# A change to a kernel

A Trainium2 kernel in Tile. Each change is traced through the code before it is run; then its result is given, and at the end why.

## The inputs

From the reference program:

~~~python
kernel_name = 'mk_prb_d1_jaxref_r4_db5d02'
~~~

The reference program's inputs, by name, type and shape:

~~~text
L0_attn_x: float32 [2, 2048, 256]
L0_attn_time_decay: float32 [256]
L0_attn_time_mix_k: float32 [1, 1, 256]
L0_attn_time_mix_v: float32 [1, 1, 256]
L0_attn_time_mix_r: float32 [1, 1, 256]
L0_attn_Wk: float32 [256, 256]
L0_attn_Wv: float32 [256, 256]
L0_attn_Wr: float32 [256, 256]
L0_attn_Wo: float32 [256, 256]
L0_attn_ln_g: float32 [256]
L0_attn_ln_b: float32 [256]
L0_ffn_W1: float32 [8, 256, 1024]
L0_ffn_b1: float32 [8, 1024]
L0_ffn_W2: float32 [8, 1024, 256]
L0_ffn_b2: float32 [8, 256]
L0_ffn_Wr: float32 [256, 8]
L0_ffn_br: float32 [8]
~~~

## The kernel

This version passes the check below. Parts that the changes do not touch are left out, as marked.

~~~python
from contextlib import ExitStack
import concourse.bass as bass
import concourse.tile as tile
from concourse import mybir
from concourse.bass import ts
from concourse.masks import make_identity
from concourse._compat import with_exitstack
F32 = mybir.dt.float32
BF16 = mybir.dt.bfloat16
F16 = mybir.dt.float16
I32 = mybir.dt.int32
AF = mybir.ActivationFunctionType
ALU = mybir.AluOpType
AX = mybir.AxisListType
PSUM = bass.MemoryType.PSUM
DRAM = bass.MemoryType.DRAM
SP = mybir.EngineType.SP
LN_EPS = 1e-5
DEN_EPS = 1e-8
FLT_MAX = 3.4028234663852886e38
@with_exitstack
def rwkv_moe_block(
    ctx: ExitStack,
    tc: tile.TileContext,
    x: bass.AP,
    time_decay: bass.AP,
    time_mix_k: bass.AP,
    time_mix_v: bass.AP,
    time_mix_r: bass.AP,
    wkT: bass.AP,
    wvT: bass.AP,
    wrT: bass.AP,
    woT: bass.AP,
    ln_g: bass.AP,
    ln_b: bass.AP,
    w1: bass.AP,
    b1: bass.AP,
    w2: bass.AP,
    b2: bass.AP,
    w_router: bass.AP,
    b_router: bass.AP,
    out: bass.AP,
):
    nc = tc.nc
    P = 128
    B, T, C = x.shape
    E, _, H = w1.shape
    K = 2
    NC = C // P
    NH = H // P
    TB = 512
    NS = TB // P
    NTOK = B * T
    NB = NTOK // TB
    BPS = T // TB
    NT = NTOK // P
    NTRI, NHALF, NPAIR, NRARE = 5, 2, 27, 11
    NWHOLE = NTRI - NHALF
    HP = P // 2
    U0 = 3 * NTRI
    NU = U0 + 2 * NPAIR + NRARE
    W3 = NPAIR + NRARE
    NW = W3 + NTRI
    NFULL = -((P * (3 * NTRI) + (E - 1) * (2 * P - 1) - K * NTOK) // (2 * P))
    assert (E, NT) == (8, 32)
    ROW = C + 4
    HT = NT // 2
    EW = 32
# ... lines 69 to 72 left out
    const = ctx.enter_context(tc.tile_pool(name="const", bufs=1))
    dram = ctx.enter_context(tc.tile_pool(name="dram", bufs=1, space=DRAM))
    small = ctx.enter_context(tc.tile_pool(name="small", bufs=2))
    w1_own = ctx.enter_context(tc.tile_pool(name="w1_own", bufs=1))
    kvr_pool = ctx.enter_context(tc.tile_pool(name="kvr", bufs=NB // 2))
    ps_h = ctx.enter_context(tc.tile_pool(name="ps_h", bufs=2, space=PSUM))
    ps_y = ctx.enter_context(tc.tile_pool(name="ps_y", bufs=2, space=PSUM))
    ps_a = ctx.enter_context(tc.tile_pool(name="ps_a", bufs=2, space=PSUM))
    ps_t = ctx.enter_context(tc.tile_pool(name="ps_t", bufs=2, space=PSUM))
    table = dram.tile([NTOK, ROW], F32, name="table")
    acc = dram.tile([NTOK + 3 * P, C], F32, name="acc")
    rare = dram.tile([NTOK + P, C], F32, name="rare")
# ... lines 85 to 87 left out
    mixes = projecting.enter_context(tc.tile_pool(name="mixes", bufs=6))
    routing = ctx.enter_context(ExitStack())
    xa_pool = routing.enter_context(tc.tile_pool(name="xa", bufs=1))
    rout = routing.enter_context(tc.tile_pool(name="rout", bufs=1))
    fronts = routing.enter_context(ExitStack())
    rpool = fronts.enter_context(tc.tile_pool(name="rpool", bufs=2, side="right"))
    order = ctx.enter_context(tc.manual_schedule())
    xts = []
    def load_x(b):
        t = rpool.tile([P, NS, C], F32, tag="x", bufs=NB - 1, name=f"x_{b}")
        if b:
            nc.sync.dma_start(t, x_t[:, ts(b, NS), :])
        else:
            for i in range(NS):
                (nc.sync, nc.scalar)[i % 2].dma_start(t[:, i, :], x_t[:, i, :])
        xts.append(t)
    load_x(0)
    br_bc = const.tile([P, E], F32, name="br_bc")
    nc.vector.memset(br_bc, 0.0)
    NV = 6
    rows = rpool.tile([NV * NC, P], F32, bufs=1, name="rows")
    b1_rows = rpool.tile([E * NH, P], F32, bufs=1, name="b1_rows")
# ... lines 110 to 119 left out
    def load_w():
        nm, src = next(sources)
        t = const.tile([P, NC, C], F32, name=nm)
        nc.sync.dma_start(t, src.rearrange("(c p) o -> p c o", p=P))
        attn_w.append(t)
# ... lines 125 to 128 left out
    early = rpool.tile([P, 1], F32, bufs=1, name="early")
# ... lines 130 to 134 left out
    wr_sb = const.tile([P, NC, EW], F32, name="wr_sb")
    nc.gpsimd.memset(wr_sb, 0.0)
    nc.sync.dma_start(wr_sb[:, :, 0:E], w_router.rearrange("(c p) e -> p c e", p=P))
    nc.sync.dma_start(br_bc, b_router.rearrange("(a e) -> a e", a=1).to_broadcast([P, E]))
# ... lines 139 to 142 left out
    ident = const.tile([P, P], F32, name="ident")
    make_identity(nc, ident)
    idle = rpool.tile([P, TB], BF16, bufs=1, name="idle")
    nc.vector.memset(idle, 0.0)
    xaTs = [None] * NB
    xaTs[0] = xa_pool.tile([P, NC, TB + 1], F32, name="xaT_0")
    nc.gpsimd.memset(xaTs[0][:, :, 0:1], 0.0)
    power = rout.tile([P, HT], F32, name="power")
    nc.vector.memset(power, -0.5)
    place = rout.tile([P, 2], F32, name="place")
    nc.gpsimd.iota(
        place, [[NPAIR, 2]], base=0, channel_multiplier=1, allow_small_or_imprecise_dtypes=True
    )
    CH = 8
    def ramp(nm, n):
        t = rout.tile([P, n, 2], F16, name=nm)
        nc.gpsimd.iota(
            t, [[1, n], [0, 2]], base=0, channel_multiplier=0,
            allow_small_or_imprecise_dtypes=True,
        )
        return t
    lo_iota, hi_iota = ramp("lo_iota", P), ramp("hi_iota", NU)
    at_pair = rout.tile([P, 1], F32, name="at_pair")
    at_unit = place[:, 1:2]
    wlim = rout.tile([P, 2 * E], F32, name="wlim")
    nc.vector.memset(wlim, 1.0)
    nc.vector.memset(wlim[:, E - 1 : E], float(1 - E))
    offs = rout.tile([P, 2], F32, name="offs")
    nc.vector.memset(offs, 0.0)
    held = rout.tile([P, 4, 2 * E], F32, name="held")
    nc.vector.memset(held, 0.0)
    prio = rout.tile([P, NT, E], F32, name="prio")
    for e in range(E):
        nc.vector.memset(prio[:, :, e : e + 1], float(E - e))
    den_eps = const.tile([P, 1], F32, name="den_eps")
    nc.vector.memset(den_eps, DEN_EPS)
    ones = const.tile([P, P], BF16, name="ones")
    nc.vector.memset(ones, 1.0)
    restart = rout.tile([P, E, NT], F32, name="restart")
    nc.vector.memset(restart, 1.0)
    nc.vector.memset(restart[:, :, 0:1], 0.0)
    restart5 = rout.tile([P, 5, E], F32, name="restart5")
    nc.vector.memset(restart5, 1.0)
    nc.vector.memset(restart5[:, :, 0:1], 0.0)
    rr_all = rout.tile([P, NT], F32, name="rr_all")
    ve_all = rout.tile([P, NT], F32, name="ve_all")
    rw = rout.tile([P, NT, ROW - C], F32, name="rw")
    sd2 = rw[:, :, 3]
    sps = [ps_y.tile([P, HT, EW], F32, tag="py", name=f"sp{h}") for h in range(2)]
    rrs, mrrs = [None] * NB, [None] * NB
    def mk(nm, shape):
        return rpool.tile(shape, F32, bufs=1, name=nm)
    NORMED = (0, 1, 4, 5, 6, 7)
    def stats(b):
        st, mv = mk(f"st_{b}", [P, NS, 6]), mk(f"mv_{b}", [P, NS, 2])
        mean, var = mv[:, :, 0], mv[:, :, 1]
        at = ts(b, NS)
        rrs[b] = rr_all[:, at]
        w, mrr = mk(f"w_{b}", [P, NS]), None
        for half in ((0, 1), (2, 3)) if b == 0 else (range(NS),):
            for i in half:
                nc.vector.bn_stats(st[:, i, :], xts[b][:, i, :])
            for i in half:
                nc.vector.bn_aggr(mv[:, i, :], st[:, i, :])
            g = slice(half[0], half[-1] + 1)
            nc.gpsimd.tensor_scalar(
                w[:, g], var[:, g], 1.0 + LN_EPS, LN_EPS * LN_EPS, ALU.mult, ALU.add
            )
            nc.gpsimd.tensor_tensor(rrs[b][:, g], w[:, g], power[:, g], ALU.pow)
        if b not in NORMED:
            less_mean, mrr = mk(f"less_mean_{b}", [P, NS]), mk(f"mrr_{b}", [P, NS])
            nc.gpsimd.tensor_scalar(less_mean, mean, -1.0, 0.0, ALU.mult, ALU.add)
            nc.gpsimd.tensor_tensor(mrr, less_mean, rrs[b], ALU.mult)
        nc.gpsimd.tensor_scalar(ve_all[:, at], var, LN_EPS, 0.0, ALU.add, ALU.add)
        mrrs[b] = (mean, mrr)
    def divisors(half):
        at = slice(half * HT, (half + 1) * HT)
        nc.gpsimd.tensor_tensor(rs[:, at], ve_all[:, at], power, ALU.pow)
    def undivided():
        inv_rr = rt("inv_rr", (P, NT))
        nc.vector.reciprocal(inv_rr, rr_all)
        nc.vector.tensor_tensor(sd2, rs, inv_rr, ALU.mult)
    x2s = [None] * NB
    def normed(b):
        xt = xts[b]
        mean, mrr = mrrs[b]
        x2 = x2s[b] = rpool.tile([P, NS, C], F32, tag="x2", bufs=3, name=f"x2_{b}")
# ... lines 230 to 240 left out
    def follow(b):
        if b > 0 and b % BPS:
            nc.gpsimd.tensor_copy(xaTs[b][:, :, 0:1], xaTs[b - 1][:, :, TB : TB + 1])
        elif b > 0:
            nc.gpsimd.memset(xaTs[b][:, :, 0:1], 0.0)
    x2Ts = [None] * NB
    def turned(b):
        x2 = x2s[b]
        x2T = x2Ts[b] = rpool.tile([P, NC, TB], F32, tag="x2T", name=f"x2T_{b}")
        if b:
            xaTs[b] = xa_pool.tile([P, NC, TB + 1], F32, name=f"xaT_{b}")
        xaT = xaTs[b]
        tps = []
        if b == 0:
            m = mixes.tile([P, NC, TB], F32, tag="mix", name="mix0_0")
            nc.vector.tensor_tensor(m[:, :, 0], vecs(5), vecs(1), ALU.mult)
            blends[0].append(m)
        for c in range(NC):
            tp = ps_t.tile([P, TB], F32, tag="pt", name=f"tp_{b}_{c}")
# ... lines 260 to 284 left out
    def turned_on():
        for c in range(NC):
            nc.vector.tensor_copy(x2Ts[0][:, c, :], first_tps[c])
    blends = [[] for _ in range(NB)]
    s8s = [None] * NB
    def scored(b):
        p8 = ps_a.tile([P, P], F32, tag="pa", name=f"p8_{b}")
        for c in range(NC):
            for t in range(NS):
                nc.tensor.matmul(
                    p8[t * EW : (t + 1) * EW, :], wr_sb[:, c, :], x2Ts[b][:, c, ts(t, P)],
                    start=(c == 0), stop=(c == NC - 1), skip_group_check=True,
                    tile_position=(0, t * EW),
                )
        s8s[b] = rpool.tile([P, P], F32, tag="s8", name=f"s8_{b}")
        nc.scalar.copy(s8s[b], p8)
    def routed(b):
        i = b * NS % HT
        sp = sps[b * NS // HT][:, i : i + NS, :]
        nc.tensor.transpose(sp.rearrange("p t e -> p (t e)"), s8s[b], ident)
    BY_DX = (1, 2)
    ahead = []
    def parts(b, i):
        m = mixes.tile([P, NC, TB], F32, tag="mix", name=f"mix{i}_{b}")
        for c in range(NC):
            nc.scalar.activation(
                m[:, c, :], xaTs[b][:, c, 0:TB], AF.Copy, scale=unmixed[:, i, c : c + 1]
            )
            if c == NC - 1:
                ahead.append(m)
            yield
    def weighted(b, i):
        for _ in parts(b, i):
            pass
    def preparer():
        for b in range(max(BY_DX) + 1, NB):
            for i in range(3):
                yield from parts(b, i)
    preparing = preparer()
    def blender():
        for b in range(NB):
            now, last = xaTs[b][:, :, 1 : TB + 1], xaTs[b][:, :, 0:TB]
            if b in BY_DX:
                dx = rpool.tile([P, NC, TB], F32, tag="dx", bufs=1, name=f"dx_{b}")
                nc.vector.tensor_tensor(dx, now, last, ALU.subtract)
            for i in range(3) if b else (1, 2):
                if b in BY_DX:
                    m = mixes.tile([P, NC, TB], F32, tag="mix", name=f"mix{i}_{b}")
# ... lines 333 to 346 left out
    def mix(n):
        for _ in range(n):
            next(blending)
    kvr = [None] * NB
    NFIRST, WITHOUT = 9, (16, 17)
    def pieces():
        done = 0
        for b in range(NB):
            pool = kvr_pool if b < NB // 2 else kvr_late
            kvr[b] = pool.tile([P, 3, NC, TB], F32, tag="kvr", name=f"kvr_{b}")
            for i, (w, f, sign) in enumerate(
                ((wk_sb, AF.Exp, 1.0), (wv_sb, AF.Copy, 1.0), (wrr_sb, AF.Exp, -1.0))
            ):
                for o in range(NC):
                    m = blends[b][i]
                    p = ps_a.tile([P, TB], F32, tag="pa", name=f"p{i}_{b}_{o}")
# ... lines 363 to 372 left out
    def some(n):
        for _ in range(n):
            next(projected)
    def rt(nm, shape=(P, NT, E), dtype=F32, tag=None):
        return rout.tile(list(shape), dtype, tag=tag or nm, name=nm)
# ... lines 378 to 381 left out
    hot = rt("hot", (P, NT, E), BF16)
    def bt(ap, n=NT):
        return ap.unsqueeze(2).to_broadcast([P, n, E])
    def be(ap):
        return ap.unsqueeze(2).to_broadcast([P, E, NT])
    def first_best(s, m, top, h):
        nc.vector.tensor_reduce(m, s, AX.X, ALU.max)
        nc.vector.tensor_tensor(cand, s, bt(m), ALU.is_equal)
        nc.vector.tensor_tensor(cand, cand, prio, ALU.mult)
        nc.vector.tensor_reduce(top, cand, AX.X, ALU.max)
        nc.vector.tensor_tensor(h, cand, bt(top), ALU.is_equal)
# ... lines 393 to 410 left out
    warm = ps_h.tile([P, TB], F32, tag="ph", name="warm")
    def keep_warm(n):
        for _ in range(n):
            nc.tensor.matmul(warm, idle[:, 0:P], idle, start=True, stop=True)
    keep_warm(13)
    stats(0)
    normed(0)
    colp = ps_t.tile([P, NV * NC], F32, tag="pt", name="colp")
    nc.tensor.transpose(colp, rows, ident[: NV * NC, : NV * NC])
    cols = const.tile([P, NV * NC], F32, name="cols")
    nc.scalar.copy(cols, colp)
    b1_cols = const.tile([P, E * NH], F32, name="b1_cols")
    b1cols = dram.tile([E, P, NH], F32, name="b1cols")
    def vecs(i):
        return cols[:, i * NC : (i + 1) * NC]
    def vec(i, c):
        return cols[:, i * NC + c : i * NC + c + 1]
    td = const.tile([P, NC], F32, name="td")
    unmixed = const.tile([P, 3, NC], F32, name="unmixed")
# ... lines 430 to 432 left out
    first_by = const.tile([P, 2, NC], F32, name="first_by")
    nc.vector.tensor_tensor(first_by[:, 0, :], vecs(4), vecs(1), ALU.mult)
    nc.vector.tensor_tensor(first_by[:, 1, :], vecs(4), unmixed[:, 0, :], ALU.mult)
    turned(0)
    stats(1)
    upper = const.tile([P, P], BF16, name="upper")
    nc.gpsimd.memset(upper, 1.0)
    nc.gpsimd.affine_select(
        out=upper, in_=upper, compare_op=ALU.is_gt, fill=0.0, base=0,
        pattern=[[1, P]], channel_multiplier=-1,
    )
    token = rout.tile([P, NT], F16, name="token")
    for i in range(2):
        nc.gpsimd.iota(
            token[:, i * HT : (i + 1) * HT], [[P, HT]], base=(-NTOK // 2, 1)[i],
            channel_multiplier=1, allow_small_or_imprecise_dtypes=True,
        )
    rest_row = rout.tile([P, NU], F32, name="rest_row")
    at = 0
    for n, size in ((NTRI, 3), (NPAIR, 2), (NRARE, 1)):
        nc.gpsimd.iota(
            rest_row[:, at : at + n * size].rearrange("p (a b) -> p a b", b=size),
            [[0, n], [P, size]],
            base=NTOK, channel_multiplier=1, allow_small_or_imprecise_dtypes=True,
        )
        at += n * size
    less = rout.tile([P, NU], F32, name="less")
    nc.gpsimd.tensor_scalar(less, rest_row, float(-NTOK // 2), 0.0, ALU.add, ALU.add)
    zero = rpool.tile([P, C], F32, bufs=1, name="zero")
    nc.gpsimd.memset(zero, 0.0)
    keep_warm(2)
    some(2)
# ... lines 465 to 468 left out
    some(2)
    turned(1)
    follow(1)
    nc.scalar.activation(td, vecs(0), AF.Exp)
# ... lines 473 to 480 left out
    mix(1)
    turned(2)
    follow(2)
    some(1)
# ... lines 485 to 536 left out
    b1p = ps_t.tile([P, E * NH], F32, tag="pt", name="b1p")
# ... lines 538 to 548 left out
    kvr_late = ctx.enter_context(tc.tile_pool(name="kvr_late", bufs=NB // 2, side="right"))
    some(6)
    pre = ps_t.tile([P, 2, E * NT], F32, tag="pt", name="pre")
    hot_e = hot.rearrange("p t e -> p e t")
    for i, m in ((1, ones), (0, upper)):
        nc.tensor.matmul(
            pre[:, i, :].rearrange("p (e t) -> p e t", e=E), m, hot_e, start=True, stop=True
        )
    diff = rt("diff", (P, NT))
    nc.gpsimd.tensor_tensor(diff, m2, m1, ALU.subtract)
    e2 = rt("e2", (P, NT))
    nc.scalar.activation(e2, diff, AF.Exp)
    tot = rt("tot", (P, NT))
    nc.gpsimd.tensor_scalar(tot, e2, 1.0, 0.0, ALU.add, ALU.add)
    mix(3)
    some(4)
# ... lines 565 to 572 left out
    rank_flat = rank.rearrange("p e t -> p (e t)")
    nc.vector.tensor_tensor(rank_flat, cum_flat, pre[:, 1, :], ALU.subtract)
    nc.vector.tensor_scalar(ni[:, 1, :], ni[:, 0, :], 8, None, ALU.logical_shift_right)
    nc.vector.tensor_scalar(ni[:, 2, :], ni[:, 0, :], 2 * P - 1, None, ALU.bitwise_and)
    nc.vector.tensor_tensor(rank_flat, rank_flat, pre[:, 0, :], ALU.add)
    vv, rem = rt("vv", (P, E)), rt("rem", (P, E))
    nc.vector.tensor_copy(rem, ni[:, 2, :])
    nc.vector.tensor_copy(vv, ni[:, 1, :])
    fhs = rt("fhs", (P, 5, E))
    over, odd = rt("over", (P, E)), rt("odd", (P, E))
    nc.vector.tensor_scalar(over, rem, float(P + 1), None, ALU.is_ge)
    g1 = rt("g1", (P, NT))
    nc.vector.scalar_tensor_tensor(odd, rem, 1.0, over, ALU.is_ge, ALU.subtract)
    nc.vector.reciprocal(g1, tot)
    wish, short, upto = rt("wish", (P, E)), rt("short", (P, E)), rt("upto", (P, 3, E))
    nc.vector.scalar_tensor_tensor(wish, vv, 1.0, odd, ALU.is_ge, ALU.mult)
    pr = rt("pr", (P, E))
    nc.vector.tensor_tensor(pr, vv, over, ALU.add)
    nc.vector.scalar_tensor_tensor(short, rem, float(HP), wish, ALU.is_le, ALU.mult)
    three = rt("three", (P, E))
    nc.vector.scalar_tensor_tensor(three, odd, -64.0, pr, ALU.mult, ALU.add)
    first = restart5[:, 0, :]
    nc.vector.tensor_tensor_scan(upto[:, 0, :], first, short, 0.0, ALU.mult, ALU.add)
    nc.vector.tensor_scalar(three, three, 3.0, None, ALU.is_ge)
    own_h, own_w = rt("own_h", (P, E)), rt("own_w", (P, E))
    nc.vector.scalar_tensor_tensor(
        own_h, upto[:, 0, :], float(NHALF), short, ALU.is_le, ALU.mult
    )
    nc.vector.tensor_tensor_scan(upto[:, 2, :], first, three, 0.0, ALU.mult, ALU.add)
    used = rt("used", (P, 2))
    nc.vector.tensor_scalar(
        used[:, 0:1], upto[:, 0, E - 1 : E], float(NHALF), -1.0, ALU.min, ALU.mult
    )
    nc.vector.tensor_tensor(wish, wish, own_h, ALU.subtract)
    nc.vector.tensor_tensor(fhs[:, 2, :], odd, own_h, ALU.subtract)
    nc.vector.tensor_tensor_scan(upto[:, 1, :], first, wish, 0.0, ALU.mult, ALU.add)
    nc.vector.tensor_tensor(pr, pr, own_h, ALU.subtract)
    nc.vector.tensor_scalar(
        used[:, 1:2], upto[:, 1, E - 1 : E], float(NWHOLE), -1.0, ALU.min, ALU.mult
    )
    nc.vector.scalar_tensor_tensor(
        own_w, upto[:, 1, :], float(NWHOLE), wish, ALU.is_le, ALU.mult
    )
    lim3 = rt("lim3", (P, 3))
    nc.vector.tensor_scalar(
        lim3[:, 0:1], used[:, 1:2], float(2 - NWHOLE), None, ALU.is_ge
    )
    nc.vector.tensor_tensor(fhs[:, 2, :], fhs[:, 2, :], own_w, ALU.subtract)
    nc.vector.tensor_tensor(pr, pr, own_w, ALU.subtract)
    nc.vector.tensor_scalar(
        lim3[:, 1:2], used[:, 1:2], lim3[:, 0:1], float(NWHOLE), ALU.subtract, ALU.add
    )
    got = rt("got", (P, 3, E))
    nc.vector.scalar_tensor_tensor(
        got[:, 0, :], upto[:, 2, :], lim3[:, 0:1], three, ALU.is_le, ALU.mult
    )
    nc.vector.tensor_scalar(
        lim3[:, 2:3], lim3[:, 1:2], used[:, 0:1], float(NHALF), ALU.add, ALU.add
    )
    nc.vector.scalar_tensor_tensor(
        got[:, 1, :], upto[:, 2, :], lim3[:, 1:2], three, ALU.is_le, ALU.mult
    )
    nc.vector.tensor_tensor(own_w, own_w, got[:, 0, :], ALU.add)
    nc.vector.scalar_tensor_tensor(
        got[:, 2, :], upto[:, 2, :], lim3[:, 2:3], three, ALU.is_le, ALU.mult
    )
    nc.vector.tensor_tensor(fhs[:, 3, :], own_w, got[:, 1, :], ALU.add)
    nc.vector.tensor_tensor(own_h, own_h, got[:, 1, :], ALU.subtract)
    nc.vector.tensor_tensor(fhs[:, 1, :], got[:, 2, :], over, ALU.is_lt)
    nc.vector.scalar_tensor_tensor(
        got[:, 0, :], got[:, 0, :], 2.0, got[:, 2, :], ALU.mult, ALU.add
    )
    nc.vector.tensor_tensor(fhs[:, 4, :], own_h, got[:, 2, :], ALU.add)
    nc.vector.tensor_tensor(pr, pr, fhs[:, 1, :], ALU.subtract)
    nc.vector.tensor_tensor(fhs[:, 0, :], pr, got[:, 0, :], ALU.subtract)
    fcum = rt("fcum", (P, 5, E))
    nc.vector.tensor_tensor_scan(
        fcum.rearrange("p a e -> p (a e)"), restart5.rearrange("p a e -> p (a e)"),
        fhs.rearrange("p a e -> p (a e)"), 0.0, ALU.mult, ALU.add,
    )
    thr = rt("thr", (P, E))
    nc.vector.tensor_scalar(thr, fhs[:, 0, :], float(2 * P), None, ALU.mult)
    fbef = rt("fbef", (P, 5, E))
    nc.vector.tensor_tensor(fbef, fcum, fhs, ALU.subtract)
    full = fcum[:, 0, E - 1 : E]
    pairs = rt("pairs", (P, 1))
    nc.vector.tensor_tensor(pairs, full, fcum[:, 1, E - 1 : E], ALU.add)
    base_t, base_o = rt("base_t", (P, E)), rt("base_o", (P, E))
    nc.vector.tensor_scalar(
        base_t, fbef[:, 3, :], float(3 * P), float(-U0 * P), ALU.mult, ALU.add
    )
    nc.vector.tensor_scalar(
        base_o, fbef[:, 4, :], float(3 * P), float((3 * NWHOLE - U0) * P), ALU.mult, ALU.add
    )
    base_h = rt("base_h", (P, E))
    nc.vector.scalar_tensor_tensor(
        base_h, fbef[:, 1, :], full, fhs[:, 1, :], ALU.add, ALU.mult
    )
    pairs_p = rt("pairs_p", (P, 1))
    nc.vector.tensor_scalar(pairs_p, pairs, float(P), None, ALU.mult)
    at_s = rt("at_s", (P, E))
    nc.vector.tensor_scalar(at_s, fbef[:, 2, :], pairs, float(P), ALU.add, ALU.mult)
    nc.vector.scalar_tensor_tensor(base_t, fhs[:, 3, :], 1.0, base_t, ALU.is_ge, ALU.mult)
    nc.vector.tensor_tensor(base_o, base_o, fhs[:, 4, :], ALU.mult)
    base_s = rt("base_s", (P, E))
    nc.vector.tensor_scalar(base_s, at_s, float(NPAIR * P), pairs_p, ALU.min, ALU.max)
    nc.vector.scalar_tensor_tensor(
        base_t, base_h, float(2 * P), base_t, ALU.mult, ALU.add
    )
    nc.vector.tensor_tensor(base_s, base_s, at_s, ALU.add)
    base_f = rt("base_f", (P, E))
    nc.vector.tensor_scalar(
        base_f, fbef[:, 0, :], float(2 * P), float(U0 * P), ALU.mult, ALU.add
    )
    nc.vector.tensor_tensor(base_s, base_s, fhs[:, 2, :], ALU.mult)
    nc.vector.tensor_tensor(base_t, base_t, base_o, ALU.add)
    delta = rt("delta", (P, E))
    nc.vector.scalar_tensor_tensor(
        delta, fcum[:, 0, :], float(-2 * P), base_t, ALU.mult, ALU.add
    )
    nc.vector.tensor_tensor(delta, delta, base_s, ALU.add)
    some(1)
    pos = rt("pos", (P, E, NT), tag="cand")
    nc.vector.tensor_tensor(pos, rank, be(thr), ALU.is_ge)
    nc.vector.tensor_tensor(pos, pos, be(delta), ALU.mult)
    nc.vector.tensor_tensor(pos, pos, rank, ALU.add)
# ... lines 699 to 701 left out
    some(1)
    nc.gpsimd.tensor_tensor(rw[:, :, 2], e2, g1, ALU.mult)
    nc.gpsimd.tensor_tensor(rw[:, :, 1], g1, rw[:, :, 2], ALU.subtract)
    nc.sync.dma_start(table_t[:, :, C:ROW], rw)
    posk = rt("posk", (P, K, NT))
    for k, h in enumerate((hot1, hot2)):
        at = rt(f"at{k}", tag=("score", "rest")[k])
        nc.vector.tensor_tensor(at, pos_t, h, ALU.mult)
        nc.vector.tensor_reduce(posk[:, k, :], at, AX.X, ALU.add)
    posi = rt("posi", (P, K * NT), I32)
    nc.vector.tensor_copy(posi, posk.rearrange("p k t -> p (k t)"))
    half = rt("half", (P, 2, K * NT), I32)
    nc.vector.tensor_scalar(half[:, 0, :], posi, P - 1, None, ALU.bitwise_and)
    nc.vector.tensor_scalar(half[:, 1, :], posi, 7, None, ALU.logical_shift_right)
    lohi = rt("lohi", (P, 2, K * NT), F16)
    nc.vector.tensor_copy(lohi, half)
# ... lines 718 to 720 left out
    whose_i = const.tile([P, NW], I32, name="whose_i")
    rarely = const.tile([P, 1], I32, name="rarely")
    mine = const.tile([P, NW], F32, name="mine")
    whose = ps_t.tile([P, NW], F32, tag="pt", name="whose")
    def experts_of_places():
        nc.vector.tensor_scalar(
            at_pair, place[:, 0:1], 0.5, NPAIR / 2, ALU.mult, ALU.add
        )
        nc.vector.tensor_copy(offs[:, 1:2], full)
        nc.vector.tensor_tensor(at_pair, at_pair, place[:, 0:1], ALU.min)
        lim = rt("lim", (P, 2, E))
        nc.vector.tensor_tensor(
            lim, fcum[:, 0:2, :], offs.unsqueeze(2).to_broadcast([P, 2, E]), ALU.add
        )
        nc.vector.scalar_tensor_tensor(
            held[:, 0, :], lim.rearrange("p a e -> p (a e)"), at_pair, wlim,
            ALU.is_le, ALU.mult,
        )
        before_s = rt("before_s", (P, 1))
        nc.vector.tensor_scalar(before_s, pairs, float(NPAIR), pairs, ALU.max, ALU.add)
        nth = rt("nth", (P, 1))
        nc.vector.tensor_tensor(nth, at_unit, before_s, ALU.subtract)
        nc.vector.tensor_scalar(held[:, 1, 0:E], fcum[:, 2, :], nth, None, ALU.is_le)
        nc.vector.tensor_scalar(
            held[:, 2:4, 0:E], fcum[:, 3:5, :], place[:, 0:1], None, ALU.is_le
        )
        by = rt("by", (P, 4))
        nc.vector.tensor_reduce(by, held, AX.X, ALU.add)
        paired = rt("paired", (P, 1))
        nc.vector.tensor_scalar(paired, nth, 0.0, None, ALU.is_lt)
        expert = rt("expert", (P, 1))
        nc.vector.tensor_scalar(
            expert, by[:, 0:1], by[:, 1:2], paired, ALU.subtract, ALU.mult
        )
        nc.vector.tensor_scalar(expert, expert, by[:, 1:2], float(E - 1), ALU.add, ALU.min)
        on_row = rt("on_row", (P, NW), BF16)
        for i, (at, n) in enumerate(((W3, NWHOLE), (W3 + NWHOLE, NHALF))):
            nc.vector.tensor_scalar(
                on_row[:, at : at + n], ident[:, 0:n], by[:, 2 + i : 3 + i], float(E - 1),
                ALU.mult, ALU.min,
            )
        nc.vector.tensor_scalar(on_row[:, 0:W3], ident[:, 0:W3], expert, None, ALU.mult)
        nc.tensor.matmul(whose, ones, on_row, start=True, stop=True)
    def experts_later():
        last = rt("last", (P, 2))
        nc.vector.tensor_scalar(last[:, 0:1], fcum[:, 2, E - 1 : E], pairs, None, ALU.add)
        nc.vector.tensor_scalar(
            last[:, 1:2], last[:, 0:1], float(NPAIR), pairs, ALU.min, ALU.max
        )
        nc.vector.tensor_scalar(
            last[:, 0:1], last[:, 0:1], last[:, 1:2], float(-2 * NPAIR), ALU.add, ALU.add
        )
        nc.vector.tensor_scalar_max(rarely, last[:, 0:1], 0.0)
        nc.vector.tensor_scalar(mine, whose, -1.0, float(E), ALU.mult, ALU.add)
    inv = ps_y.tile([P, NU], F32, tag="py", name="inv")
    opool = routing.enter_context(tc.tile_pool(name="opool", bufs=3))
    MIX, SOME = (0, 1, 0, 1, 0, 1, 0, 1), (1, 1, 1, 1, 1, 1, 1, 0)
    for i0 in range(0, K * NT, CH):
        tables = []
        for nm, n, src, ramp2 in (("a", P, lo, lo_iota), ("b", NU, hi, hi_iota)):
            t = opool.tile([P, CH // 2, n, 2], F16, tag=f"oh_{nm}", name=f"oh_{nm}_{i0}")
# ... lines 782 to 787 left out
            )
            tables.append(t)
        a, bq = tables
        bt_ = opool.tile([P, CH // 2, NU, 2], F16, tag="oh_t", name=f"oh_t_{i0}")
# ... lines 792 to 810 left out
    into = const.tile([P, NU], I32, name="into")
    nc.vector.scalar_tensor_tensor(into, row, float(NTOK // 2), empty, ALU.add, ALU.add)
    frm = const.tile([P, NU], I32, name="frm")
# ... lines 814 to 823 left out
    gpool = ctx.enter_context(tc.tile_pool(name="gpool", bufs=4, side="right"))
    wpool = ctx.enter_context(tc.tile_pool(name="wpool", bufs=2, side="right"))
    before, carry = {}, {}
    def scans(b, o):
        first = b % BPS == 0
        ek, v = kvr[b][:, 0, o, :], kvr[b][:, 1, o, :]
        decay = td[:, o : o + 1].to_broadcast([P, TB])
        last = [0.0, 0.0] if first else carry[o]
        d = a1.tile([P, TB], F32, tag=f"den{o}", name=f"den_{b}_{o}")
        n = a1.tile([P, TB], F32, tag=f"num{o}", name=f"num_{b}_{o}")
        nc.vector.tensor_tensor_scan(d, decay, ek, last[0], ALU.mult, ALU.add)
        kv = a1.tile([P, TB], F32, tag="kv", name=f"kv_{b}_{o}")
        nc.vector.tensor_tensor(kv, ek, v, ALU.mult)
        nc.vector.tensor_tensor_scan(n, decay, kv, last[1], ALU.mult, ALU.add)
        before[o] = (d, n)
        if (b + 1) % BPS:
            carry[o] = []
            for i, t in enumerate((d, n)):
                c = small.tile([P, 1], F32, tag=f"last{o}{i}", name=f"last{i}_{b}_{o}")
                nc.vector.tensor_copy(c, t[:, TB - 1 : TB])
                carry[o].append(c)
    def gated(b, o):
        d, n = before[o]
        er = kvr[b][:, 2, o, :]
        dn = a1.tile([P, TB], F32, tag="dn", name=f"dn_{b}_{o}")
        nc.scalar.activation(dn, d, AF.Identity, bias=den_eps)
        nc.vector.scalar_tensor_tensor(dn, er, 1.0, dn, ALU.add, ALU.mult)
        nc.vector.reciprocal(dn, dn)
        nc.vector.tensor_tensor(
            kvr[b][:, 0, o, :].rearrange("p (n m) -> p m n", n=NS),
            n.rearrange("p (m n) -> p m n", n=NS), dn.rearrange("p (m n) -> p m n", n=NS),
            ALU.mult,
        )
    seq = []
    for i in range(NPAIR - NFULL):
        seq.append(NPAIR - 1 - i)
        if i < NTRI:
            seq.append(W3 + i)
    SW = len(seq)
    seq += list(range(NFULL - 1, -1, -1))
    NSTEP = len(seq)
    seq += list(range(NPAIR, W3))
    assert len(seq) == NW
    def units(w):
        if w >= W3:
            return [3 * (w - W3) + i for i in range(3)]
        return [U0 + 2 * w, U0 + 2 * w + 1] if w < NPAIR else [U0 + NPAIR + w]
    def sizes(w):
        return [P, P, HP if w >= W3 + NWHOLE else P][: len(units(w))]
    weights, rows_of, xTs, gates = {}, {}, {}, {}
    def expert_of(s):
        w = seq[s]
        return nc.values_load(
            whose_i[0:1, w : w + 1], engines=[SP], min_val=0, max_val=E - 1,
            skip_runtime_bounds_check_because="held to the experts by a minimum above",
        )
    def load_first(s):
        ev = expert_of(s)
        pool = wpool if s % 3 else w1_own
        b1_sb = pool.tile([P, NH], F32, tag="b1", name=f"b1_{s}")
        nc.sync.dma_start(b1_sb, b1cols[bass.ds(ev, 1)].rearrange("a p h -> p (a h)"))
        w1_sb = pool.tile([P, NC, H], F32, tag="w1", name=f"w1_{s}")
        nc.sync.dma_start(w1_sb, w1[bass.ds(ev, 1)].rearrange("a (c p) h -> p (a c) h", p=P))
        weights[s, 1] = (w1_sb, b1_sb)
    def load_second(s):
        ev = expert_of(s)
        b2_sb = wpool.tile([P, C], F32, tag="b2", name=f"b2_{s}")
        nc.sync.dma_start(b2_sb, b2[bass.ds(ev, 1), :].to_broadcast([P, C]))
        w2_sb = wpool.tile([P, NH, C], F32, tag="w2", name=f"w2_{s}")
        nc.sync.dma_start(w2_sb, w2[bass.ds(ev, 1)].rearrange("a (c p) d -> p (a c) d", p=P))
        weights[s, 2] = (w2_sb, b2_sb)
    def gather(s):
        rows_of[s] = []
        for i, (u, n) in enumerate(zip(units(seq[s]), sizes(seq[s]))):
            g = gpool.tile(
                [P, ROW], F32, tag=f"xg{i}", bufs=4 if i < 2 else 2, name=f"xg_{s}_{i}"
            )[0:n, :]
            nc.gpsimd.indirect_dma_start(
                out=g, out_offset=None, in_=table,
                in_offset=bass.IndirectOffsetOnAxis(ap=frm[0:n, u : u + 1], axis=0),
                bounds_check=NTOK - 1,
            )
            rows_of[s].append(g)
    def unnorm(s):
        for g in rows_of[s]:
            nc.vector.tensor_scalar(
                g[:, 0:C], g[:, 0:C], g[:, C + 3 : C + 4], None, ALU.mult
            )
    def gate(s):
        gates[s] = []
        for i, g in enumerate(rows_of[s]):
            n = g.shape[0]
            gm = small.tile([P, 1], F32, tag=f"gm{i}", name=f"gm_{s}_{i}")[0:n, :]
            nc.vector.tensor_scalar(
                gm, g[:, C : C + 1], mine[0:n, seq[s] : seq[s] + 1], g[:, C + 1 : C + 2],
                ALU.is_equal, ALU.mult,
            )
            g1_ = small.tile([P, 1], F32, tag=f"gate{i}", bufs=3, name=f"gate_{s}_{i}")[0:n, :]
            nc.vector.tensor_tensor(g1_, gm, g[:, C + 2 : C + 3], ALU.add)
            gates[s].append(g1_)
    def turn(s):
        n = sum(g.shape[0] for g in rows_of[s])
        xT = xTs[s] = gpool.tile([P, NC, n], F32, tag="xT", bufs=2, name=f"xT_{s}")
        chunks = [range(NC)] if n <= 2 * P else [[c] for c in range(NC)]
        for cs in chunks:
            xp = ps_t.tile([P, len(cs), n], F32, tag="pt", name=f"xp_{s}_{cs[0]}")
            for i, g in enumerate(rows_of[s]):
                m = g.shape[0]
                for c in cs:
                    nc.tensor.transpose(
                        xp[:, c - cs[0], i * P : i * P + m], g[:, ts(c, P)], ident[0:m, 0:m]
                    )
            nc.vector.tensor_copy(xT[:, cs[0] : cs[-1] + 1, :], xp)
    def first_product(s):
        w1_sb, b1_sb = weights[s, 1]
        xT = xTs[s]
        n = xT.shape[2]
        hs = []
        for j in range(NH):
            hp = ps_h.tile([P, n], F32, tag="ph", name=f"hp_{s}_{j}")
            for c in range(NC):
                nc.tensor.matmul(
                    hp, w1_sb[:, c, ts(j, P)], xT[:, c, :], start=(c == 0), stop=(c == NC - 1)
                )
            h = hpool.tile([P, 3 * P], F32, tag="h", name=f"h_{s}_{j}")
            nc.scalar.activation(h[:, 0:n], hp, AF.Relu, bias=b1_sb[:, j : j + 1])
            hs.append(h)
        return hs
    def second_product(s, hs, i):
        w2_sb, b2_sb = weights[s, 2]
        u = units(seq[s])[i]
        n = sizes(seq[s])[i]
        yp = ps_y.tile([P, C], F32, tag="py", name=f"yp_{s}_{i}")
        y = ypool.tile([P, C], F32, tag="y", name=f"y_{s}_{i}")[0:n, :]
        if n == P:
            for j in range(NH):
                nc.tensor.matmul(
                    yp, hs[j][:, ts(i, P)], w2_sb[:, j, :], start=(j == 0), stop=(j == NH - 1)
                )
            nc.vector.tensor_tensor(y, yp, b2_sb, ALU.add)
        else:
            for j in range(NH // 2):
                for k in range(2):
                    nc.tensor.matmul(
                        yp[k * HP : (k + 1) * HP, :],
                        hs[j + k * NH // 2][:, i * P : i * P + n], w2_sb[:, j + k * NH // 2, :],
                        start=(j == 0), stop=(j == NH // 2 - 1), skip_group_check=True,
                        tile_position=(0, k * HP),
                    )
            nc.scalar.copy(y, yp[HP:P, :])
            nc.vector.tensor_tensor(y, y, b2_sb[0:n, :], ALU.add)
            nc.vector.tensor_tensor(y, yp[0:HP, :], y, ALU.add)
        nc.vector.tensor_scalar(y, y, gates[s][i], None, ALU.mult)
        to, last = out_rows, NTOK - 1
# ... lines 978 to 999 left out
    a1 = ctx.enter_context(tc.tile_pool(name="a1", bufs=1))
    hpool = ctx.enter_context(tc.tile_pool(name="hpool", bufs=NH + 2))
    ypool = ctx.enter_context(tc.tile_pool(name="ypool", bufs=5))
# ... lines 1003 to 1034 left out
    def as_rows(b, i):
        return kvr[b][:, i].rearrange("p c t -> p (c t)").rearrange("p (n d) -> p n d", d=C)
    for b in range(NB):
        size = NS if b in (NB - 3, NB - 2) else 2
# ... lines 1039 to 1041 left out
    for i, (b, t, n) in enumerate(late):
        pool, tag = pools[i // 2 % 4]
        op = pool.tile([P, n, C], F32, tag=tag, name=f"op_{b}_{t}")
# ... lines 1045 to 1078 left out
_P = "L0_attn_"
_F = "L0_ffn_"
_INS = [
# ... lines 1082 to 1085 left out
_TRANSPOSED = {_P + "Wk", _P + "Wv", _P + "Wr", _P + "Wo"}
def kernel(**inputs):
# ... lines 1088 to 1094 left out
    for name in _INS:
# ... lines 1096 to 1098 left out
        args.append(
            nc.dram_tensor(
# ... lines 1101 to 1103 left out
    shape = _np.asarray(inputs[_P + "x"]).shape
    o = nc.dram_tensor("out_0_dram", shape, _mybir.dt.float32, kind="ExternalOutput").ap()
# ... lines 1106 to 1110 left out
~~~

## The check

Each version is built for the chip and then run in the instruction-level simulator with its race detector on. The run must end, and the outputs must be finite and agree with the reference within bounds. A version can fail by a data race, a semaphore race, a deadlock, NaN or inf, wrong values, a read of memory that it has not written, or a refusal by the build. The simulator fills memory that was never written with NaN and refuses most reads of bytes that still belong to an earlier tile. Tile gives a tile its slot at its first write; tiles of one tag take their slots in the order in which the code first writes them, while other ready work may be reordered; a deadlock over slots is found when the kernel is built. The race detector takes semaphore waits and drains, with what follows from them, as order. Queue order serves between TensorE's matmuls and transposes, except in the row-tile case below; on another engine it does not order a compute instruction's write after an earlier compute instruction's read, whatever the distance. It also counts as data races, when nothing orders them, two engines on one PSUM bank and 32-partition quadrant, reads included; two matmuls from different row tiles of one tiling mode into one bank and quadrant; and two Pool instructions in which different Q7 cores both read or both write the same 16 partitions, the cores being counted from each operand's start partition. A wait on an engine's compute instruction covers its earlier compute instructions. Most reads of SBUF or PSUM bytes last written under another tensor's name are refused, padding included.

## Change 1, to the kernel above

~~~diff
--- before.py
+++ after.py
@@ -54,13 +54,14 @@
     NB = NTOK // TB
     BPS = T // TB
     NT = NTOK // P
-    NTRI, NHALF, NPAIR, NRARE = 5, 2, 27, 11
+    NTRI, NHALF, NPART, NPAIR, NRARE = 5, 2, 2, 25, 17
     NWHOLE = NTRI - NHALF
     HP = P // 2
-    U0 = 3 * NTRI
+    U0 = 3 * (NTRI + NPART)
     NU = U0 + 2 * NPAIR + NRARE
     W3 = NPAIR + NRARE
-    NW = W3 + NTRI
+    WP = W3 + NTRI
+    NW = WP + NPART
     NFULL = -((P * (3 * NTRI) + (E - 1) * (2 * P - 1) - K * NTOK) // (2 * P))
     assert (E, NT) == (8, 32)
     ROW = C + 4
@@ -169,7 +170,7 @@
     nc.vector.memset(wlim[:, E - 1 : E], float(1 - E))
     offs = rout.tile([P, 2], F32, name="offs")
     nc.vector.memset(offs, 0.0)
-    held = rout.tile([P, 4, 2 * E], F32, name="held")
+    held = rout.tile([P, 5, 2 * E], F32, name="held")
     nc.vector.memset(held, 0.0)
     prio = rout.tile([P, NT, E], F32, name="prio")
     for e in range(E):
@@ -181,9 +182,12 @@
     restart = rout.tile([P, E, NT], F32, name="restart")
     nc.vector.memset(restart, 1.0)
     nc.vector.memset(restart[:, :, 0:1], 0.0)
-    restart5 = rout.tile([P, 5, E], F32, name="restart5")
-    nc.vector.memset(restart5, 1.0)
-    nc.vector.memset(restart5[:, :, 0:1], 0.0)
+    restart6 = rout.tile([P, 6, E], F32, name="restart6")
+    nc.vector.memset(restart6, 1.0)
+    nc.vector.memset(restart6[:, :, 0:1], 0.0)
+    base_3 = rout.tile([P, 3, E], F32, name="base_3")
+    for i, n in enumerate((0, NWHOLE, NTRI)):
+        nc.gpsimd.memset(base_3[:, i, :], float((3 * n - U0) * P))
     rr_all = rout.tile([P, NT], F32, name="rr_all")
     ve_all = rout.tile([P, NT], F32, name="ve_all")
     rw = rout.tile([P, NT, ROW - C], F32, name="rw")
@@ -578,20 +582,28 @@
     vv, rem = rt("vv", (P, E)), rt("rem", (P, E))
     nc.vector.tensor_copy(rem, ni[:, 2, :])
     nc.vector.tensor_copy(vv, ni[:, 1, :])
-    fhs = rt("fhs", (P, 5, E))
+    fhs = rt("fhs", (P, 6, E))
     over, odd = rt("over", (P, E)), rt("odd", (P, E))
     nc.vector.tensor_scalar(over, rem, float(P + 1), None, ALU.is_ge)
     g1 = rt("g1", (P, NT))
     nc.vector.scalar_tensor_tensor(odd, rem, 1.0, over, ALU.is_ge, ALU.subtract)
     nc.vector.reciprocal(g1, tot)
-    wish, short, upto = rt("wish", (P, E)), rt("short", (P, E)), rt("upto", (P, 3, E))
+    wish, short, upto = rt("wish", (P, E)), rt("short", (P, E)), rt("upto", (P, 4, E))
+    first = restart6[:, 0, :]
+    part = rt("part", (P, E))
+    nc.vector.scalar_tensor_tensor(part, rem, float(P + HP), over, ALU.is_le, ALU.mult)
     nc.vector.scalar_tensor_tensor(wish, vv, 1.0, odd, ALU.is_ge, ALU.mult)
+    nc.vector.tensor_tensor_scan(upto[:, 3, :], first, part, 0.0, ALU.mult, ALU.add)
+    nc.vector.scalar_tensor_tensor(short, rem, float(HP), wish, ALU.is_le, ALU.mult)
+    nc.vector.scalar_tensor_tensor(
+        fhs[:, 5, :], upto[:, 3, :], float(NPART), part, ALU.is_le, ALU.mult
+    )
     pr = rt("pr", (P, E))
+    nc.vector.tensor_tensor(over, over, fhs[:, 5, :], ALU.subtract)
+    three = rt("three", (P, E))
+    nc.vector.tensor_tensor(three, odd, fhs[:, 5, :], ALU.add)
     nc.vector.tensor_tensor(pr, vv, over, ALU.add)
-    nc.vector.scalar_tensor_tensor(short, rem, float(HP), wish, ALU.is_le, ALU.mult)
-    three = rt("three", (P, E))
-    nc.vector.scalar_tensor_tensor(three, odd, -64.0, pr, ALU.mult, ALU.add)
-    first = restart5[:, 0, :]
+    nc.vector.scalar_tensor_tensor(three, three, -64.0, pr, ALU.mult, ALU.add)
     nc.vector.tensor_tensor_scan(upto[:, 0, :], first, short, 0.0, ALU.mult, ALU.add)
     nc.vector.tensor_scalar(three, three, 3.0, None, ALU.is_ge)
     own_h, own_w = rt("own_h", (P, E)), rt("own_w", (P, E))
@@ -645,24 +657,21 @@
     nc.vector.tensor_tensor(fhs[:, 4, :], own_h, got[:, 2, :], ALU.add)
     nc.vector.tensor_tensor(pr, pr, fhs[:, 1, :], ALU.subtract)
     nc.vector.tensor_tensor(fhs[:, 0, :], pr, got[:, 0, :], ALU.subtract)
-    fcum = rt("fcum", (P, 5, E))
+    fcum = rt("fcum", (P, 6, E))
     nc.vector.tensor_tensor_scan(
-        fcum.rearrange("p a e -> p (a e)"), restart5.rearrange("p a e -> p (a e)"),
+        fcum.rearrange("p a e -> p (a e)"), restart6.rearrange("p a e -> p (a e)"),
         fhs.rearrange("p a e -> p (a e)"), 0.0, ALU.mult, ALU.add,
     )
     thr = rt("thr", (P, E))
     nc.vector.tensor_scalar(thr, fhs[:, 0, :], float(2 * P), None, ALU.mult)
-    fbef = rt("fbef", (P, 5, E))
+    fbef = rt("fbef", (P, 6, E))
     nc.vector.tensor_tensor(fbef, fcum, fhs, ALU.subtract)
     full = fcum[:, 0, E - 1 : E]
     pairs = rt("pairs", (P, 1))
     nc.vector.tensor_tensor(pairs, full, fcum[:, 1, E - 1 : E], ALU.add)
-    base_t, base_o = rt("base_t", (P, E)), rt("base_o", (P, E))
-    nc.vector.tensor_scalar(
-        base_t, fbef[:, 3, :], float(3 * P), float(-U0 * P), ALU.mult, ALU.add
-    )
-    nc.vector.tensor_scalar(
-        base_o, fbef[:, 4, :], float(3 * P), float((3 * NWHOLE - U0) * P), ALU.mult, ALU.add
+    base_t, base_o = rt("base_t", (P, E)), rt("base_o", (P, 3, E))
+    nc.vector.scalar_tensor_tensor(
+        base_o, fbef[:, 3:6, :], float(3 * P), base_3, ALU.mult, ALU.add
     )
     base_h = rt("base_h", (P, E))
     nc.vector.scalar_tensor_tensor(
@@ -672,20 +681,21 @@
     nc.vector.tensor_scalar(pairs_p, pairs, float(P), None, ALU.mult)
     at_s = rt("at_s", (P, E))
     nc.vector.tensor_scalar(at_s, fbef[:, 2, :], pairs, float(P), ALU.add, ALU.mult)
-    nc.vector.scalar_tensor_tensor(base_t, fhs[:, 3, :], 1.0, base_t, ALU.is_ge, ALU.mult)
-    nc.vector.tensor_tensor(base_o, base_o, fhs[:, 4, :], ALU.mult)
+    nc.vector.scalar_tensor_tensor(
+        base_o, fhs[:, 3:6, :], 1.0, base_o, ALU.is_ge, ALU.mult
+    )
     base_s = rt("base_s", (P, E))
     nc.vector.tensor_scalar(base_s, at_s, float(NPAIR * P), pairs_p, ALU.min, ALU.max)
-    nc.vector.scalar_tensor_tensor(
-        base_t, base_h, float(2 * P), base_t, ALU.mult, ALU.add
-    )
+    nc.vector.tensor_reduce(base_t, base_o.rearrange("p a e -> p e a"), AX.X, ALU.add)
     nc.vector.tensor_tensor(base_s, base_s, at_s, ALU.add)
     base_f = rt("base_f", (P, E))
     nc.vector.tensor_scalar(
         base_f, fbef[:, 0, :], float(2 * P), float(U0 * P), ALU.mult, ALU.add
     )
     nc.vector.tensor_tensor(base_s, base_s, fhs[:, 2, :], ALU.mult)
-    nc.vector.tensor_tensor(base_t, base_t, base_o, ALU.add)
+    nc.vector.scalar_tensor_tensor(
+        base_t, base_h, float(2 * P), base_t, ALU.mult, ALU.add
+    )
     delta = rt("delta", (P, E))
     nc.vector.scalar_tensor_tensor(
         delta, fcum[:, 0, :], float(-2 * P), base_t, ALU.mult, ALU.add
@@ -742,9 +752,9 @@
         nc.vector.tensor_tensor(nth, at_unit, before_s, ALU.subtract)
         nc.vector.tensor_scalar(held[:, 1, 0:E], fcum[:, 2, :], nth, None, ALU.is_le)
         nc.vector.tensor_scalar(
-            held[:, 2:4, 0:E], fcum[:, 3:5, :], place[:, 0:1], None, ALU.is_le
-        )
-        by = rt("by", (P, 4))
+            held[:, 2:5, 0:E], fcum[:, 3:6, :], place[:, 0:1], None, ALU.is_le
+        )
+        by = rt("by", (P, 5))
         nc.vector.tensor_reduce(by, held, AX.X, ALU.add)
         paired = rt("paired", (P, 1))
         nc.vector.tensor_scalar(paired, nth, 0.0, None, ALU.is_lt)
@@ -754,7 +764,7 @@
         )
         nc.vector.tensor_scalar(expert, expert, by[:, 1:2], float(E - 1), ALU.add, ALU.min)
         on_row = rt("on_row", (P, NW), BF16)
-        for i, (at, n) in enumerate(((W3, NWHOLE), (W3 + NWHOLE, NHALF))):
+        for i, (at, n) in enumerate(((W3, NWHOLE), (W3 + NWHOLE, NHALF), (WP, NPART))):
             nc.vector.tensor_scalar(
                 on_row[:, at : at + n], ident[:, 0:n], by[:, 2 + i : 3 + i], float(E - 1),
                 ALU.mult, ALU.min,
@@ -854,9 +864,11 @@
             n.rearrange("p (m n) -> p m n", n=NS), dn.rearrange("p (m n) -> p m n", n=NS),
             ALU.mult,
         )
+    turns = list(range(NPAIR - 1, NFULL - 1, -1))
+    turns[1:1] = list(range(WP, NW))
     seq = []
-    for i in range(NPAIR - NFULL):
-        seq.append(NPAIR - 1 - i)
+    for i, w in enumerate(turns):
+        seq.append(w)
         if i < NTRI:
             seq.append(W3 + i)
     SW = len(seq)
@@ -866,9 +878,11 @@
     assert len(seq) == NW
     def units(w):
         if w >= W3:
-            return [3 * (w - W3) + i for i in range(3)]
+            return [3 * (w - W3) + i for i in range(3 if w < WP else 2)]
         return [U0 + 2 * w, U0 + 2 * w + 1] if w < NPAIR else [U0 + NPAIR + w]
     def sizes(w):
+        if w >= WP:
+            return [P, HP]
         return [P, P, HP if w >= W3 + NWHOLE else P][: len(units(w))]
     weights, rows_of, xTs, gates = {}, {}, {}, {}
     def expert_of(s):
@@ -894,13 +908,13 @@
         weights[s, 2] = (w2_sb, b2_sb)
     def gather(s):
         rows_of[s] = []
-        for i, (u, n) in enumerate(zip(units(seq[s]), sizes(seq[s]))):
+        for i, u in enumerate(units(seq[s])):
             g = gpool.tile(
                 [P, ROW], F32, tag=f"xg{i}", bufs=4 if i < 2 else 2, name=f"xg_{s}_{i}"
-            )[0:n, :]
+            )
             nc.gpsimd.indirect_dma_start(
                 out=g, out_offset=None, in_=table,
-                in_offset=bass.IndirectOffsetOnAxis(ap=frm[0:n, u : u + 1], axis=0),
+                in_offset=bass.IndirectOffsetOnAxis(ap=frm[:, u : u + 1], axis=0),
                 bounds_check=NTOK - 1,
             )
             rows_of[s].append(g)
@@ -912,28 +926,25 @@
     def gate(s):
         gates[s] = []
         for i, g in enumerate(rows_of[s]):
-            n = g.shape[0]
+            n = sizes(seq[s])[i]
             gm = small.tile([P, 1], F32, tag=f"gm{i}", name=f"gm_{s}_{i}")[0:n, :]
             nc.vector.tensor_scalar(
-                gm, g[:, C : C + 1], mine[0:n, seq[s] : seq[s] + 1], g[:, C + 1 : C + 2],
+                gm, g[0:n, C : C + 1], mine[0:n, seq[s] : seq[s] + 1], g[0:n, C + 1 : C + 2],
                 ALU.is_equal, ALU.mult,
             )
             g1_ = small.tile([P, 1], F32, tag=f"gate{i}", bufs=3, name=f"gate_{s}_{i}")[0:n, :]
-            nc.vector.tensor_tensor(g1_, gm, g[:, C + 2 : C + 3], ALU.add)
+            nc.vector.tensor_tensor(g1_, gm, g[0:n, C + 2 : C + 3], ALU.add)
             gates[s].append(g1_)
     def turn(s):
-        n = sum(g.shape[0] for g in rows_of[s])
+        n, turned = sum(sizes(seq[s])), P * len(rows_of[s])
         xT = xTs[s] = gpool.tile([P, NC, n], F32, tag="xT", bufs=2, name=f"xT_{s}")
         chunks = [range(NC)] if n <= 2 * P else [[c] for c in range(NC)]
         for cs in chunks:
-            xp = ps_t.tile([P, len(cs), n], F32, tag="pt", name=f"xp_{s}_{cs[0]}")
+            xp = ps_t.tile([P, len(cs), turned], F32, tag="pt", name=f"xp_{s}_{cs[0]}")
             for i, g in enumerate(rows_of[s]):
-                m = g.shape[0]
                 for c in cs:
-                    nc.tensor.transpose(
-                        xp[:, c - cs[0], i * P : i * P + m], g[:, ts(c, P)], ident[0:m, 0:m]
-                    )
-            nc.vector.tensor_copy(xT[:, cs[0] : cs[-1] + 1, :], xp)
+                    nc.tensor.transpose(xp[:, c - cs[0], ts(i, P)], g[:, ts(c, P)], ident)
+            nc.vector.tensor_copy(xT[:, cs[0] : cs[-1] + 1, :], xp[:, :, 0:n])
     def first_product(s):
         w1_sb, b1_sb = weights[s, 1]
         xT = xTs[s]
~~~

### Trace

1. The hunks in order.
   - Constants: NTRI 5, NHALF 2, new NPART 2, NPAIR 27 to 25, NRARE 11 to 17, U0, WP, NW. They set the widths of every `NU` and `NW` tile.
   - `held` goes from 4 to 5 rows.
   - `restart5` becomes `restart6`, and new `base_3` [P, 3, E] is written by Pool memsets.
   - `fhs` has 6 rows and `upto` 4. New `part`, and `over` and `three` altered.
   - `fcum` and `fbef` have 6 rows. `base_o` becomes [P, 3, E].
   - `base_t` is formed by a reduce, then an add of `base_h`.
   - `held[:, 2:5]`, `by` with 5 columns, `on_row` with a third range at WP.
   - `turns` and `seq`; `units` and `sizes` gain a kind for w >= WP.
   - `gather` takes 128 rows for each unit (tags xg0 to xg2). `gate` slices to n.
   - `turn` transposes 128 rows per unit into a wider `xp` (tag pt) and copies the first n columns.

2. The constants. Before: U0 = 15, NU = 15 + 54 + 11 = 80, W3 = 38, NW = 43. After: U0 = 3 * 7 = 21, NU = 21 + 50 + 17 = 88, W3 = 42, WP = 47, NW = 49. NTOK = 32 * 128 = 4096. NFULL = -((128 * 15 + 7 * 255 - 8192) // 256) = -((-4487) // 256) = 18, unchanged.

3. Does `assert len(seq) == NW` hold? `turns` is 24 down to 18, seven entries, with 47 and 48 inserted after the first, so nine. The loop adds W3 + 0 to W3 + 4 after the first five, giving SW = 14. Then 18 full pairs give NSTEP = 32, and range(25, 42) adds 17 for 49. It equals NW, so the assert passes.

4. Do unit numbers tile 0..87? Triples w = 42..46 give 0..14. Parts w = 47, 48 give 3 * 5 = 15, 16 and 18, 19; units 17 and 20 are unused. Pairs give 21..70, rare ones 71..87. All are inside 88.

5. Placement of a part expert. `part` is rem <= 192 times over, so rem is 129..192. The row base is (3 * NTRI - U0) * P = (15 - 21) * P, plus 3P per earlier part, and U0 * P comes in with `base_f`. This gives unit 15, then 18, matching `units`. Can one expert hold both a part and a triple? `three` becomes -64 * (odd + part) + pr, which is below 3 when part is taken. `wish` requires odd, hence rem at most 128, so `own_h` and `own_w` exclude it. The reduce over `a` therefore sums at most one nonzero base.

6. First readers of the new names. `first = restart6[:, 0, :]` is read after both memsets of `restart6`. `base_3` is written for i = 0, 1, 2 before `base_o` reads it. `fhs` row 5 is written before `over` subtracts it, rows 0 to 4 are written as before, and the scan of 48 values follows. `upto` row 3 is written by its scan before use. `held` is memset whole. Nothing in this arithmetic is unwritten.

7. The operands. `fbef[:, 3:6, :]` and `base_3` are both [P, 3, E] F32 in SBUF, starting at partition 0, legal for VectorE. The reduce reads `p e a` over X and gives [P, E].

8. Which tiles have width NU and are filled piece by piece? `rest_row = rout.tile([P, NU], F32, name="rest_row")` is now [128, 88]. Its only printed writer is `for n, size in ((NTRI, 3), (NPAIR, 2), (NRARE, 1))`, which no hunk touches. Trips by hand:
   - at = 0, n = 5, size = 3: columns 0..14, at = 15.
   - at = 15, n = 25, size = 2: columns 15..64, at = 65.
   - at = 65, n = 17, size = 1: columns 65..81, at = 82.

   The loop ends at 82. Before the change the same sum was 15 + 54 + 11 = 80 = NU. Now columns 82..87 get no iota.

9. Could someone else write columns 82..87 before a read? The very next statements are `less = rout.tile([P, NU], ...)` and `nc.gpsimd.tensor_scalar(less, rest_row, float(-NTOK // 2), 0.0, ALU.add, ALU.add)`. No printed line or gap stands between the loop and that read. The operand is the whole of `rest_row`, 88 columns, so 6 columns times 128 partitions of unwritten bytes are read. The name is created just above the loop, so no earlier line can have filled it. The read is unconditional and does not depend on data or on the schedule.

10. A side effect of the same loop: columns 15..20, the part units, get the pattern meant for pairs, and the rare columns 82..87 have no resting row. Those are value or index matters that come later than the read in step 9.

11. `gather` with full rows. For a half unit, `frm[:, u : u + 1]` uses 128 indices. `frm` is [P, NU], and its filling is partly left out. The destination g is a full [P, ROW] tile, so the output rows match the index count. How empty places are brought into bounds is not printed, so no finding rests on it.

12. `turn`. The old condition n <= 2P puts [P, NC, 256] F32 in one `pt` tile, and C = 256, NC = 2 fits one 2 KiB bank. A part step has n = 192, turned = 256: 2 * 256 * 4 = 2048 bytes, exactly a bank. A half triple has n = 320, turned = 384 per chunk, 1536 bytes. Transposes write all `turned` columns and the copy reads n of them. The Trainium skill's PSUM page limits one output to one bank, and each output of 128 columns keeps inside it.

13. Space. `opool` grows by 8 columns * 4 * 2 * 2 = 128 bytes in two tags over three buffers, 768 bytes, and the small row tiles grow by tens of bytes. The total cannot be formed from the printed lines and the growth is small.

14. Weighing. Sequence, bases, names and PSUM sizes hold up. The certain fault is the width of `rest_row`: 88 columns read by `less`, 82 written. It sits early in the program, before routing and before any part step, and needs no particular schedule. The simulator holds NaN in those never written bytes. The forecast is a read of memory that was never written, at the `less` instruction.

Verdict before the run: it reads memory that it has not written, or goes out of bounds (chance of passing: 3 in 100).

### Result

The version read memory that it had not written, or went out of bounds.

~~~text
RuntimeError: Attempt to read data for sbuf tensor rest_row_295 (id: 70) accessed memory that's partially uninitialized
~~~

## Trying a fix

Steps 8 and 9 of the trace found this fault: the message names `rest_row`, whose iotas stop at column 82 of 88 before `less` reads it. The two three-unit part blocks lack an entry; counting `NTRI + NPART` blocks of size 3 also cures step 10's shifted patterns.

~~~diff
--- before.py
+++ after.py
@@ -454,5 +454,5 @@
     rest_row = rout.tile([P, NU], F32, name="rest_row")
     at = 0
-    for n, size in ((NTRI, 3), (NPAIR, 2), (NRARE, 1)):
+    for n, size in ((NTRI + NPART, 3), (NPAIR, 2), (NRARE, 1)):
         nc.gpsimd.iota(
             rest_row[:, at : at + n * size].rearrange("p (a b) -> p a b", b=size),
~~~

The iotas now cover 21 + 50 + 17 = 88 columns, all of `rest_row`. Parts 15, 16 and 18, 19 get the first two of three resting rows, and pairs start at 21. No tile grows. The left-out lines that fill `frm`, scatter results and step through the rare units remain the risk: the early failure may have hidden a fault there. The printed bases and counts agree, so a pass is the likelier outcome. Chance of passing: 76 in 100.

The patched version passed the check.

The run confirms that all of `rest_row` is written before `less` reads it, and the patched version passes the whole check; it was not run on a chip. The patch cures the fault at its source and gives up no part of the change. Columns 17 and 20 also get resting rows, though `units` never names them. The printed lines show no other place to mend. The forecast's doubt about left-out lines did not come true in this run.

## Why change 1 failed

The deciding rule, that memory never written may as a rule not be read, comes from the check. In the kernel before the change the segments summed to 15 + 54 + 11 = 80, equal to `NU`, and that equality protected the loop. Merely filling the missing columns would have left pair units 65 to 70 with the single-unit pattern, in which both units of a pair get the same resting rows. Whether that does harm depends on left-out lines.

On a chip (not run) those six columns would hold whatever bytes lay there, and they feed `less`. Whether a live row is then damaged depends on left-out lines that form `row` and `empty`, so harm is likely but not settled.

The trace in hindsight. Step 8 decided it, by running the loop out against the width, and step 9 made the read certain by quoting the instruction right after the loop. Recounted: NFULL 18, SW 14, NSTEP 32, NW 49, and 768 bytes in `opool` all hold. Step 10's misplaced patterns in columns 15 to 20 are absent from the patched version; step 10 did not list columns 65 to 70, pair units given the rare pattern, which belong to the same fault. Step 11 left the filling of `frm` open, since it is partly left out. The patched version settles for the simulator that the full-row gather and the wider `xp` are accepted.

To carry over. When a change adds a new kind of unit to a total such as `NU`, recount every loop that fills a tile of that width segment by segment, checking both its final column and where each segment starts.
